# A change to a kernel

A Trainium2 kernel in raw Bass. Each change is traced through the code before it is run; then its result is given, and at the end why.

## The inputs

From the reference program:

~~~python
kernel_name = 'mk_prb_d1_jaxref_r4_de8ee5'
~~~

The reference program's inputs, by name, type and shape:

~~~text
L0_attn_X: float32 [8, 512, 256]
L0_attn_Wq: float32 [16, 256, 128]
L0_attn_bq: float32 [16, 128]
L0_attn_Wk: float32 [16, 256, 128]
L0_attn_bk: float32 [16, 128]
L0_attn_Wv: float32 [16, 256, 64]
L0_attn_bv: float32 [16, 64]
L0_attn_Wo: float32 [1024, 256]
L0_attn_bo: float32 [256]
L0_attn_gamma: float32 [256]
L0_attn_beta: float32 [256]
L0_attn_lam: float32 []
L0_ffn_switch_w: float32 [256, 8]
L0_ffn_switch_b: float32 [8]
L0_ffn_w1: float32 [8, 256, 1024]
L0_ffn_b1: float32 [8, 1024]
L0_ffn_w2: float32 [8, 1024, 256]
L0_ffn_b2: float32 [8, 256]
~~~

## The kernel

This version passes the check below. Parts that the changes do not touch are left out, as marked.

~~~python
from contextlib import ExitStack
import concourse.bass as bass
from concourse import mybir
F32 = mybir.dt.float32
F32R = mybir.dt.float32r
I32 = mybir.dt.int32
U32 = mybir.dt.uint32
ALU = mybir.AluOpType
ACT = mybir.ActivationFunctionType
AXX = mybir.AxisListType.X
P, LOG_P = 128, 7
B, S, E = 8, 512, 256
H, D = 16, 64
T = B * S
NT = T // P
KT = E // P
EPS = 1e-5
SCALE = float(D) ** -0.5
OUT_SCALE = 1.0 - 0.8
NE, F = 8, 1024
FT = F // P
FFN_TILE = 256
FFN_TILES = (T + NE * (FFN_TILE - 1)) // FFN_TILE
SLOTS = FFN_TILES * FFN_TILE
FS = FFN_TILE // P
MAXT = T // FFN_TILE
PAIRS = H // 2
QT = S // P
# ... lines 29 to 37 left out
MOMENT_STEPS, RECIPROCAL_STEP = 9, 5
def moments_first(nc, step, stats, mom):
    v = nc.vector
    mean, dif, ve, rec = (mom[:, k, :] for k in (0, 2, 3, 4))
    v.tensor_tensor(mean, stats[:, :, 1], stats[:, :, 4], ALU.add)
    v.tensor_tensor(dif, stats[:, :, 1], stats[:, :, 4], ALU.subtract)
    step(v.tensor_tensor(ve, stats[:, :, 2], stats[:, :, 5], ALU.add))
    v.tensor_scalar(mean, mean, 0.5, None, ALU.mult)
    v.tensor_scalar(dif, dif, 0.5, None, ALU.mult)
    step(v.tensor_scalar(ve, ve, 1.0 / E, EPS, ALU.mult, ALU.add))
    step(v.tensor_tensor(dif, dif, dif, ALU.mult))
    step(v.tensor_tensor(ve, ve, dif, ALU.add))
    step(v.reciprocal(rec, ve))
def moments_second(nc, dve, step, mom, s_root, roots):
    v = nc.vector
    rstd, dif, ve, root = (mom[:, k, :] for k in (1, 2, 3, 5))
    dve.wait_ge(s_root, roots)
    step(v.tensor_tensor(dif, root, root, ALU.mult))
    step(v.tensor_tensor(dif, dif, ve, ALU.mult))
    step(v.tensor_scalar(dif, dif, -0.5, 1.5, ALU.mult, ALU.add))
    step(v.tensor_tensor(rstd, root, dif, ALU.mult))
GROUP = 2 * P
GROUPS = T // GROUP
TURNS = ((0, 2), (2, 9), (9, 16))
# ... lines 62 to 68 left out
FIRST_SHIFT = MOMENT_STEPS + 1
def front_stage(nc, ins, wp_d, xn_d, oW_d, oP_d, consts, slot_u, prob, tile_expert, token, ahead, s_ost):
    with ExitStack() as ctx:
        def sb(name, shape, dt=F32):
            return ctx.enter_context(nc.sbuf_tensor(name, shape, dt))
        def ps(name, shape):
            return ctx.enter_context(nc.psum_tensor(name, shape, F32))
        def sem(name):
            return ctx.enter_context(nc.semaphore(name))
# ... lines 78 to 114 left out
        moment_tiles, (ex,) = then([(f"stats{i}", [P, c, 6], F32) for i, c in enumerate(counts)]
                                + [(f"mom{i}", [P, 7, c], F32) for i, c in enumerate(counts)],
                                [("e", [P, EX, 2, S], F32)])
        stats, mom = moment_tiles[0:len(TURNS)], moment_tiles[len(TURNS):]
# ... lines 119 to 121 left out
        (xin,), pTs = then([("xin", [P, NT, E], F32)],
# ... lines 123 to 127 left out
        tiles, tile_end, base = sb("tiles", [P, NE]), sb("tile_end", [P, NE]), sb("base", [P, NE])
# ... lines 129 to 136 left out
        s_const, s_sw, s_bias = sem("n_const"), sem("n_sw"), sem("n_bias")
        s_x = [sem(f"n_x{n}") for n in range(GROUPS)]
        s_xst, s_stat, s_m, s_root, s_xn = sem("n_xst"), sem("n_stat"), sem("n_mom"), sem("n_root"), sem("n_xn")
        s_xnd = sem("n_xnd")
        s_xtr, s_xT, s_swhi, s_swlo = sem("n_xtr"), sem("n_xT"), sem("n_swhi"), sem("n_swlo")
        s_raw, s_rawv = [sem(f"w_raw{a}") for a in range(2)], [sem(f"w_rawv{a}") for a in range(2)]
        s_wvhi, s_wvlo = sem("w_vhi"), sem("w_vlo")
        s_wqs = sem("w_qs")
        s_wqhi, s_wqlo, s_wst = sem("w_qhi"), sem("w_qlo"), [sem(f"w_st{j}") for j in range(2)]
        s_ones, s_slots, s_hot, s_table, s_token, s_hot_dve = (sem(f"r_{x}") for x in ("ones", "slots", "hot", "table", "token", "hot_dve"))
        s_marks = sem("r_marks")
        s_lg, s_rd, s_re, s_rank, s_route = sem("r_lg"), sem("r_dve"), sem("r_exp"), sem("r_rank"), sem("r_route")
        s_w, s_wv = [sem(f"a_w{j}") for j in range(2)], [sem(f"a_wv{a}") for a in range(2)]
        s_dup = [[sem(f"a_dup{j}{u}") for u in range(2)] for j in range(2)]
        s_xhi, s_xlo = sem("a_xhi"), sem("a_xlo")
        s_proj, s_hi, s_lo, s_vp, s_v = sem("a_proj"), sem("a_hi"), sem("a_lo"), sem("a_vp"), sem("a_v")
        s_score, s_max, s_exp = sem("a_score"), sem("a_max"), sem("a_exp")
        s_rec, s_e2, s_comb = sem("a_rec"), sem("a_e2"), sem("a_comb")
        s_tr, s_pT, s_pv, s_ohi, s_o = sem("a_tr"), sem("a_pT"), sem("a_pv"), sem("a_ohi"), sem("a_o")
        s_lam, s_bq = sem("a_lam"), sem("a_bq")
# ... lines 157 to 181 left out
        def one_hot(engine, c, s_done):
            engine.tensor_scalar(low_hot_of(c), marks[:, 0:P], line[:, c:c + 1], None, ALU.is_equal)
            engine.tensor_scalar(high_hot[:, c, :], marks[:, P:P + SC], column[:, c:c + 1],
                                 consts[:, C_TOKEN + c:C_TOKEN + c + 1], ALU.is_equal, ALU.mult).then_inc(s_done, 1)
# ... lines 186 to 205 left out
        def normed(n):
            if n in ACT_GROUPS:
                return s_xn, 2 * ACT_GROUPS.index(n) + 2
            return s_xnd, 2 * DVE_GROUPS.index(n) + 2
# ... lines 210 to 214 left out
        def _(sp):
# ... lines 216 to 284 left out
            for n in range(9, GROUPS):
# ... lines 286 to 333 left out
        def _(pool):
            def split_x(quarter):
# ... lines 336 to 342 left out
                nc.gpsimd.tensor_tensor(xl[:, :, quarter * P:(quarter + 1) * P], x, hi.bitcast(F32), ALU.subtract
                                        ).then_inc(s_xlo, 1)
            def low_v(pair):
                pool.wait_ge(s_wvhi, pair + 1)
                nc.gpsimd.tensor_tensor(wv_of(pair, 1), wv_of(pair, 1, wv_raw), wv_of(pair, 0).bitcast(F32),
                                        ALU.subtract).then_inc(s_wvlo, 1)
            def store_xn(n):
                pool.wait_ge(*normed(n))
                pool.dma_start(xn_v[n], xin[:, 2 * n:2 * n + 2, :]).then_inc(s_xst, 16)
            def low_qk(pair, half):
                pool.wait_ge(s_wqhi, 2 * pair + half + 1)
                j, a, b = pair % 2, half * HALF, (half + 1) * HALF
                nc.gpsimd.tensor_tensor(w[j][:, 1, a:b], raw[j][:, a:b], w[j][:, 0, a:b].bitcast(F32),
                                        ALU.subtract).then_inc(s_wqlo, 1)
            for e in range(NE):
                last_op = nc.gpsimd.memset(weight[:, e:e + 1], float(NE - e))
            last_op.then_inc(s_ones, 1)
            low_qk(0, 0)
            pool.wait_ge(s_xhi, 1)
            nc.gpsimd.tensor_tensor(xl[:, :, 0:S], xT[:, :, 0:S], xh[0][:, :, :].bitcast(F32), ALU.subtract
# ... lines 363 to 366 left out
            nc.gpsimd.tensor_tensor(wv[0][:, 1, :, 2 * P:WVC], sw[:, :, :], wv[0][:, 0, :, 2 * P:WVC].bitcast(F32),
                                    ALU.subtract).then_inc(s_swlo, 1)
# ... lines 369 to 373 left out
            for n in range(7, GROUPS):
                store_xn(n)
            for g in range(STEPS):
# ... lines 377 to 382 left out
                nc.gpsimd.tensor_scalar(e2, e2, rrec[:, g % 4, 1:2], lam[:, 0:1], ALU.mult, ALU.mult).then_inc(s_e2, 1)
# ... lines 384 to 407 left out
            for s in range(FS):
                ahead.gather(pool, 1, s)
        @block.scalar
        def _(act):
# ... lines 412 to 426 left out
            def root(i):
                act.wait_ge(s_m, FIRST_SHIFT * i + RECIPROCAL_STEP)
                nc.scalar.activation(mom[i][:, 5, :], mom[i][:, 4, :], ACT.Sqrt).then_inc(s_root, 1)
            def normalise(n):
                i = turn_of(n)
                act.wait_ge(s_m, FIRST_SHIFT * (i + 1))
                for s in range(2):
                    c = 2 * (n - TURNS[i][0]) + s
                    tile = xin[:, 2 * n + s, :]
                    nc.scalar.activation(tile, tile, ACT.Identity, bias=mom[i][:, 6, c:c + 1],
                                         scale=mom[i][:, 1, c:c + 1]).then_inc(s_xn, 1)
# ... lines 438 to 451 left out
            def copy_pT(g):
                pair, st = g // TPP, g % TPP
                act.wait_ge(s_tr, g + 1)
                if g == 0:
                    act.wait_ge(s_xst, 16 * GROUPS)
# ... lines 457 to 468 left out
            root(0)
# ... lines 470 to 481 left out
            root(1)
# ... lines 483 to 494 left out
            root(2)
# ... lines 496 to 505 left out
            for n in range(11, GROUPS):
                evacuate(n)
            for g in range(STEPS):
# ... lines 509 to 516 left out
                for m in range(2):
# ... lines 518 to 524 left out
                    nc.scalar.activation(ex[:, g % EX, m, :], p_score[g % 2][:, m, :], ACT.Exp,
                                         bias=nmax[:, g % 2, m:m + 1],
                                         accum_out=rsum[:, g % 4, m:m + 1]).then_inc(s_exp, 1)
# ... lines 528 to 563 left out
        def _(dve):
            vec = nc.vector
            done = {i: 0 for i in range(len(TURNS))}
            def step_of(i):
                def step(ins_):
                    done[i] += 1
                    ins_.then_inc(s_m, 1)
                    dve.wait_ge(s_m, FIRST_SHIFT * i + done[i])
                return step
            def statistics(i):
                a, b = TURNS[i]
                for n in range(a, b):
                    dve.wait_ge(s_x[n], 16)
                    for s in range(2):
                        vec.bn_stats(stats[i][:, 2 * (n - a) + s, :], xin[:, 2 * n + s, :]).then_inc(s_stat, 1)
                dve.wait_ge(s_stat, 2 * b)
                moments_first(nc, step_of(i), stats[i], mom[i])
            def shift_and_scale(i):
                step = step_of(i)
                moments_second(nc, dve, step, mom[i], s_root, i + 1)
                step(vec.scalar_tensor_tensor(out=mom[i][:, 6, :], in0=mom[i][:, 0, :], scalar=-1.0,
                                              in1=mom[i][:, 1, :], op0=ALU.mult, op1=ALU.mult))
            def normalise(n):
                i = turn_of(n)
                for s in range(2):
                    c = 2 * (n - TURNS[i][0]) + s
                    tile = xin[:, 2 * n + s, :]
                    vec.tensor_scalar(tile, tile, mom[i][:, 0, c:c + 1], mom[i][:, 1, c:c + 1],
                                      ALU.subtract, ALU.mult).then_inc(s_xnd, 1)
            def routing():
                done = [0]
                def step(ins_):
                    done[0] += 1
                    ins_.then_inc(s_rd, 1)
                def ready():
                    dve.wait_ge(s_rd, done[0])
                dve.wait_ge(s_lg, NT)
                step(vec.tensor_reduce(col[:, :], lg[:, :, :], AXX, ALU.max))
                yield
                ready()
                step(vec.tensor_tensor(lg[:, :, :], lg[:, :, :], col[:, :].unsqueeze(2).to_broadcast(tne),
                                       ALU.subtract))
# ... lines 606 to 610 left out
                step(vec.tensor_reduce(den[:, :], exr[:, :, :], AXX, ALU.add))
                yield
                ready()
                step(vec.reciprocal(prob[:, :], den[:, :]))
                yield
                dve.wait_ge(s_ones, 2)
                step(vec.tensor_tensor(exr[:, :, :], oh[:, :, :], weight[:, :].unsqueeze(1).to_broadcast(tne),
                                       ALU.mult))
                yield
                ready()
                step(vec.tensor_reduce(col[:, :], exr[:, :, :], AXX, ALU.max))
                yield
                ready()
                step(vec.tensor_tensor(oh[:, :, :], exr[:, :, :], col[:, :].unsqueeze(2).to_broadcast(tne),
                                       ALU.is_equal))
                yield
                assert done[0] == ONEHOT
                dve.wait_ge(s_rank, 1)
                cnt = pC.rearrange("p t e -> p e t")
                for e in range(NE):
                    last_op = vec.tensor_tensor_scan(inc[:, e, :], ones[:, 0:NT], cnt[:, e, :], 0.0,
                                                     ALU.mult, ALU.add)
                step(last_op)
                yield
                ready()
                step(vec.tensor_tensor(exc[:, :, :], inc[:, :, :], cnt, ALU.subtract))
                yield
                ready()
                step(vec.tensor_tensor(lg[:, :, :], pR, exc[:, :, :].rearrange("p e t -> p t e"), ALU.add))
                yield
                em = [P, NE, MAXT]
                step(vec.tensor_tensor(more, inc[:, :, NT - 1:NT].to_broadcast(em),
                                       consts[:, C_J:C_J + MAXT].unsqueeze(1).to_broadcast(em), ALU.is_gt))
                yield
                ready()
                step(vec.tensor_reduce(tiles[:, :], more, AXX, ALU.add))
                yield
                ready()
                step(vec.tensor_tensor_scan(tile_end[:, :], ones[:, 0:NE], tiles[:, :], 0.0, ALU.mult, ALU.add))
                yield
                ready()
                step(vec.tensor_tensor(base[:, :], tile_end[:, :], tiles[:, :], ALU.subtract))
                yield
                ready()
                step(vec.tensor_scalar(base[:, :], base[:, :], float(FFN_TILE), None, ALU.mult))
                yield
                ready()
                step(vec.tensor_tensor(lg[:, :, :], lg[:, :, :], base[:, :].unsqueeze(1).to_broadcast(tne), ALU.add))
                yield
                ready()
                step(vec.tensor_tensor(lg[:, :, :], lg[:, :, :], oh[:, :, :], ALU.mult))
                yield
                ready()
                step(vec.tensor_reduce(col[:, :], lg[:, :, :], AXX, ALU.add))
# ... lines 665 to 675 left out
                vec.scalar_tensor_tensor(out=line[:, :], in0=column[:, :], scalar=-float(P), in1=col[:, :],
                                         op0=ALU.mult, op1=ALU.add).then_inc(s_slots, 1)
                yield
                fe = [P, FFN_TILES, NE]
                step(vec.tensor_tensor(past, tile_end[:, :].unsqueeze(1).to_broadcast(fe),
                                       consts[:, C_T:C_T + FFN_TILES].unsqueeze(2).to_broadcast(fe), ALU.is_le))
                yield
                ready()
                step(vec.tensor_reduce(te_f[:, :], past, AXX, ALU.add))
# ... lines 685 to 691 left out
            def low_part(pair, what):
# ... lines 693 to 696 left out
                vec.scalar_tensor_tensor(out=parts[what[0]][u][:, 1, :], in0=bank_of(pair, what)[:, :], scalar=b,
                                         in1=parts[what[0]][u][:, 0, :].bitcast(F32),
                                         op0=ALU.add, op1=ALU.subtract).then_inc(s_lo, 1)
            def add_bv(n):
# ... lines 701 to 704 left out
                rows = bv[:, 2 * P * (it % QT):2 * P * (it % QT + 1)]
                banks = v_banks(n)
                if not with_logits(n):
                    vec.tensor_tensor(v[it % 2][:, 2 * half:2 * half + 2, :],
                                      banks[0][0].rearrange("p (t d) -> p t d", d=2 * P),
                                      rows.unsqueeze(1).to_broadcast([P, 2, 2 * P]), ALU.add).then_inc(s_v, 1)
                    return
                for s, (bank, o) in enumerate(banks):
                    t = n // PAIRS * QT + 2 * half + s
                    vec.tensor_tensor(lg[:, t, :], bank[:, 2 * P:WVC], swb[:, :], ALU.add).then_inc(s_lg, 1)
                    last_op = vec.tensor_tensor(v[it % 2][:, 2 * half + s, :], bank[:, 0:2 * P], rows, ALU.add)
                last_op.then_inc(s_v, 1)
            def reciprocals(g):
                dve.wait_ge(s_exp, 2 * g + 2)
                vec.reciprocal(rrec[:, g % 4, :], rsum[:, g % 4, :]).then_inc(s_rec, 1)
            def combine(g):
# ... lines 721 to 724 left out
                vec.scalar_tensor_tensor(out=pm[:, g % 4, :], in0=ex[:, g % EX, 0, :], scalar=rrec[:, g % 4, 0:1],
                                         in1=ex[:, g % EX, 1, :], op0=ALU.mult, op1=ALU.add).then_inc(s_comb, 1)
            def low_o(pair):
                dve.wait_ge(s_ohi, parted(pair))
                vec.tensor_tensor(oT[:, 1, :], p_pv[:, :], oT[:, 0, :].bitcast(F32), ALU.subtract
                                  ).then_inc(s_o, 1)
# ... lines 731 to 737 left out
            vec.tensor_scalar(bias[:, :, 0:2], bias[:, :, 0:2], SCALE, None, ALU.mult).then_inc(s_bq, 1)
            vec.tensor_scalar(lam[:, :], lam[:, :], -1.0, None, ALU.mult).then_inc(s_lam, 1)
# ... lines 740 to 745 left out
            for n in range(9, GROUPS):
# ... lines 747 to 750 left out
            for g in range(STEPS):
# ... lines 752 to 755 left out
                vec.tensor_reduce(nmax[:, g % 2, :], p_score[g % 2][:, :, :], AXX, ALU.max,
# ... lines 757 to 766 left out
                if st == 2 and pair >= 2 and not whole(pair - 2):
                    low_o(pair - 2)
# ... lines 769 to 780 left out
            assert next(route_on, "over") == "over"
# ... lines 782 to 785 left out
            def w1_low(n):
                for k in range(KT):
                    dve.wait_ge(ahead.s_w1hi, KT * n + k + 1)
                    w1p = ahead.tiles["w1p"][n]
                    vec.tensor_tensor(w1p[:, 1, k, :], ahead.tiles["w1"][n][:, k, :], w1p[:, 0, k, :].bitcast(F32),
                                      ALU.subtract).then_inc(ahead.s_w1lo, 1)
            w1_low(0)
            low_o(NPAIRS - 2)
            dve.wait_ge(ahead.s_xhi, 1)
            vec.tensor_tensor(ahead.xsp[0][:, 1, :, :], ahead.p_x[0][:, :, :], ahead.xsp[0][:, 0, :, :].bitcast(F32),
                              ALU.subtract).then_inc(ahead.s_xlo, 1)
            w1_low(1)
        @block.tensor
        def _(pe):
            def transpose_x(n):
                pe.wait_ge(*normed(n))
                if n >= 4:
                    pe.wait_ge(s_xT, n - 3)
                for k in range(KT):
                    for s in range(2):
                        last_op = nc.tensor.transpose(pX[n % 4][:, k, s * P:(s + 1) * P],
                                                      xin[:, 2 * n + s, k * P:(k + 1) * P], ident)
                last_op.then_inc(s_xtr, 1)
# ... lines 809 to 814 left out
            def project(pair, what):
# ... lines 816 to 839 left out
                for k in range(KT):
                    for c, (a, b) in enumerate(((0, 0), (0, 1), (1, 0))):
                        last_op = nc.tensor.matmul(bank[:, :], weights(j, a, what[0], u, k), x_part(batch, b, k, 0, S),
                                                   start=(k == 0 and c == 0), stop=(k == KT - 1 and c == 2))
                last_op.then_inc(s_proj, 1)
            def values(n):
# ... lines 846 to 858 left out
                for s, (bank, o) in enumerate(v_banks(n)):
                    c = (2 * half + s) * P
                    for k in range(KT):
                        for i, (a, b) in enumerate(((0, 0), (0, 1), (1, 0))):
                            last_op = nc.tensor.matmul(bank[:, o:o + columns], x_part(batch, a, k, c, c + P),
                                                       wv[it % 2][:, b, k, 0:columns],
                                                       start=(k == 0 and i == 0), stop=(k == KT - 1 and i == 2))
                last_op.then_inc(s_vp, 1)
            def scores(g):
# ... lines 868 to 873 left out
                for m in range(2):
                    for part in range(2):
                        last_op = nc.tensor.matmul(p_score[g % 2][:, m, :],
                                                   qs[j][u][:, m, qt * P:(qt + 1) * P], ks[j][u][:, m, part, :],
                                                   start=(part == 0), stop=(part == 1))
                last_op.then_inc(s_score, 1)
            def transposes(g):
# ... lines 881 to 885 left out
                for k in range(QT):
                    last_op = nc.tensor.transpose(p_tr[:, k, :], pm[:, g % 4, k * P:(k + 1) * P], ident)
                last_op.then_inc(s_tr, 1)
            def times_v(pair, key_tiles):
# ... lines 890 to 897 left out
                for k in key_tiles:
                    for u in range(2):
                        c = j * P + u * D
                        last_op = nc.tensor.matmul(p_pv[u * D:(u + 1) * D, :], v[it % 2][:, k, c:c + D],
                                                   pT[j][u][:, k, :], start=(k == 0), stop=(k == QT - 1))
                if key_tiles[-1] == QT - 1:
                    last_op.then_inc(ahead.s_last_pv if pair == NPAIRS - 1 else s_pv, 1)
            def find_tokens(quarter):
# ... lines 906 to 910 left out
                for c in range(NT // 4 * quarter, NT // 4 * (quarter + 1)):
                    last_op = nc.tensor.matmul(p_token, low_hot_of(c), high_hot[:, c, :],
                                               start=(c == 0), stop=(c == NT - 1))
                if quarter == 3:
                    last_op.then_inc(s_table, 1)
            def first_transposes():
                pe.wait_ge(s_token, 1)
                pe.wait_ge(ahead.landed["xs"][0], 16 * FS)
                for k in range(KT):
                    for s in range(FS):
                        last_op = nc.tensor.transpose(ahead.p_x[0][:, k, s * P:(s + 1) * P],
                                                      ahead.tiles["xs"][0][s][:, k * P:(k + 1) * P], ident)
                last_op.then_inc(ahead.s_tr, 1)
# ... lines 924 to 934 left out
            for n in range(11, GROUPS):
                transpose_x(n)
            pe.wait_ge(s_xT, GROUPS)
# ... lines 938 to 964 left out
class Ahead:
    def __init__(self, nc, ins, xn_d, tile_expert, token, oT, warm, sem):
        sems = {k: [sem(f"f_{k}{j}") for j in range(2)] for k in ("xs", "w1", "w2", "b1", "b2")}
        self.oT, self.warm = oT, warm
        self.s_tr, self.s_xhi, self.s_xlo = sem("f_tr"), sem("f_xhi"), sem("f_xlo")
        self.s_w1hi, self.s_w1lo = sem("f_w1hi"), sem("f_w1lo")
        self.s_last_pv, self.s_last_hi, self.s_last_lo = sem("a_last_pv"), sem("a_last_hi"), sem("a_last_lo")
        self.nc, self.ins, self.xn_d, self.tile_expert, self.token, self.landed = nc, ins, xn_d, tile_expert, token, sems
        self.rest = [P, FS * 2 * E + 2 * FT + 2 * E]
        self.p_last = None
        with ExitStack() as early:
            def two(name, shape, dt=F32):
                return [early.enter_context(nc.sbuf_tensor(f"{name}_{j}", shape, dt)) for j in range(2)]
            self.tiles = {"w1p": two("w1p", [P, 2, KT, F], F32R), "w1": two("w1", [P, KT, F]),
                          "w2": two("w2", [P, FT, E])}
            self.tiles["xs"] = [two(f"xs{j}", [P, E]) for j in range(FS)]
            self.tiles["b1"], self.tiles["b2"] = two("b1", [P, FT]), two("b2", [P, E])
            two("w2p_place", [P, 2, FT, E])
            self.xsp = two("xsp", [P, 2, KT, FFN_TILE], F32R)
        with ExitStack() as early:
            for bank in range(6):
                early.enter_context(nc.psum_tensor(f"bank{bank}", [P, S], F32))
            self.p_x = [early.enter_context(nc.psum_tensor(f"p_x{j}", [P, KT, FFN_TILE], F32)) for j in range(2)]
# ... lines 988 to 995 left out
    def gather(self, pool, n, s):
        c = n * FS + s
        pool.indirect_dma_start(
            out=self.tiles["xs"][n % 2][s][:, :], out_offset=None, in_=self.xn_d,
            in_offset=bass.IndirectOffsetOnAxis(ap=self.token[:, c:c + 1], axis=0)
        ).then_inc(self.landed["xs"][n % 2], 16)
def ffn_and_output_stage(nc, ins, ys_d, oW_d, oP_d, consts, tile_expert, slot_u, prob, ahead, s_oT, out):
    with ExitStack() as ctx:
        def sb(name, shape, dt=F32):
            return ctx.enter_context(nc.sbuf_tensor(name, shape, dt))
        def ps(name, shape):
            return ctx.enter_context(nc.psum_tensor(name, shape, F32))
        def sem(name):
# ... lines 1009 to 1014 stand in the diff
            with ExitStack() as early:
                was = [early.enter_context(nc.sbuf_tensor(*x)) for x in first]
            return was, [ctx.enter_context(nc.sbuf_tensor(*x)) for x in second]
        w1p, w1, w2, b1, b2, xs = (ahead.tiles[k] for k in ("w1p", "w1", "w2", "b1", "b2", "xs"))
        sb("w1p_home", [P, 2, KT, F])
        op0 = sb("op0", o_shape, F32R)
        of = [sb(f"of{c}", [P, WHOLE, G]) for c in range(2)]
        sb("of_home", [P, 2 * (KT * F - WHOLE * G)])
        op1 = sb("op1", o_shape, F32R)
        sb("loads_home", ahead.rest)
        w2p = [sb(f"w2p_{j}", [P, 2, FT, E], F32R) for j in range(2)]
        xsp, p_x = ahead.xsp, ahead.p_x
        sb("xsp_home", [P, 2, 2, KT, FFN_TILE])
        (h,), acc = then([("h", [P, HG, 2, FFN_TILE], F32)], [(f"acc{r}", [P, 2, E], F32) for r in range(R)])
        hp0 = sb("hp0", [P, 2, FT, FFN_TILE], F32R)
        (hp1,), (op2,) = then([("hp1", [P, 2, FT, FFN_TILE], F32R)], [("op2", o_shape, F32R)])
        hp, op = [hp0, hp1], [op0, op1, op2]
        y = [sb(f"y{j}", [P, FS, E]) for j in range(2)]
        wo, wop = sb("wo", [P, PAIRS, E]), sb("wop", [P, 2, PAIRS, E], F32R)
        BO_LOW = 32
        rows, bo_rows, bop = sb("rows", [P, 3, E]), sb("bo_rows", [P, E]), sb("bop", [P, E], F32R)
        ones, ones_r = sb("out_ones", [P, P]), sb("ones_r", [P, P], F32R)
# ... lines 1037 to 1044 stand in the diff
        p_o = p_x + [ps(f"p_o{a}", [P, 2, E]) for a in range(2)]
        ps("p_x_home", [P, 2 * S])
        def sems(name):
            return [sem(f"{name}{j}") for j in range(2)]
        s_xs, s_w1, s_w2, s_b1, s_b2 = (ahead.landed[k] for k in ("xs", "w1", "w2", "b1", "b2"))
# ... lines 1050 to 1059 stand in the diff
        s_hhi, s_hlo = sem("f_hhi"), sem("f_hlo")
        s_w2hi, s_w2lo, s_w2lo_dve = sem("f_w2hi"), sem("f_w2lo"), sem("f_w2lo_dve")
        ident = consts[:, C_ID:C_ID + P]
        ys_v = ys_d.rearrange("(n s p) e -> n p s e", s=FS, p=P)
        THREE = ((0, 0), (0, 1), (1, 0))
        X_AT, HALF_F = 1, FT // 2
        LOOPED = FFN_TILES - 1
        assert LOOPED % 2 == 0 and LOOPED >= 6
        def op_free(engine, n):
            if n == 0:
                engine.wait_ge(s_h, HG * (FFN_TILES - 1))
            elif n == 1:
# ... lines 1072 to 1075 left out
            else:
                engine.wait_ge(s_oy, n - OPS + 1)
# ... lines 1078 to 1090 left out
        def turns(body, before_last=None, after_third=None):
            def run(engine):
# ... lines 1093 to 1096 left out
                with engine.Fori(1, LOOPED // 2 - 1) as i:
# ... lines 1098 to 1106 left out
        def _(sp):
# ... lines 1108 to 1129 left out
            def store(n, j):
                sp.wait_ge(s_yb, n + 1)
                sp.dma_start(ys_v[bass.ds(n, 1)].rearrange("a p s e -> (a p) s e"), y[j][:, :, :]
                             ).then_inc(s_st[j], 16)
# ... lines 1134 to 1137 left out
            def load_x(n):
                if n >= R:
                    sp.wait_ge(s_out, 2 * (n - R) + 2)
                sp.dma_start(x[n % R][:, :, :], x_v[n]).then_inc(s_x[n % R], 16)
# ... lines 1142 to 1146 left out
            def load_parts(n):
                op_free(sp, n)
                for c in range(2):
                    sp.dma_start(op[n % OPS][:, c, WHOLE:PAIRS, :].bitcast(F32), oP_v[:, c, :, n * G:(n + 1) * G]
                                 ).then_inc(s_op[n % OPS], 16)
            def first_of_output():
                sp.dma_start(wo[:, :, :], ins["wo"]).then_inc(s_wo, 16)
                sp.dma_start(rows[:, :, :], ins["out_rows"]).then_inc(s_rows_in, 16)
                sp.wait_ge(s_oT, 16 * B * PAIRS)
                for n in range(R):
# ... lines 1157 to 1167 left out
            def store_out(n):
                sp.wait_ge(s_out, 2 * n + 2)
                sp.dma_start(out_v[n], acc[n % R][:, :, :]).then_inc(s_ost[n % R], 16)
            for n in range(GROUPS):
                if n + OPS < GROUPS:
                    load_whole(n + OPS)
                    load_parts(n + OPS)
                if n >= 2:
                    store_out(n - 2)
                    if n - 2 + R < GROUPS:
                        load_x(n - 2 + R)
            store_out(GROUPS - 2)
            store_out(GROUPS - 1)
            for r in range(R):
                sp.wait_ge(s_ost[r], 16 * (GROUPS // R))
            sp.wait_ge(s_st[0], 16 * (LOOPED // 2 + 1))
            sp.wait_ge(s_st[1], 16 * (LOOPED // 2))
        @block.gpsimd
        def _(pool):
            nc.gpsimd.memset(ones[:, :], 1.0).then_inc(s_ones, 1)
            nc.gpsimd.memset(bo_rows[:, :], 0.0).then_inc(s_ones, 1)
            def gather(n):
                pool.wait_ge(s_tr, n - 1)
                for s in range(FS):
                    ahead.gather(pool, n, s)
            for n in range(FFN_TILES):
# ... lines 1194 to 1199 left out
                nc.gpsimd.tensor_tensor(w2p[j][:, 1, 0:f, :], w2[j][:, 0:f, :], w2p[j][:, 0, 0:f, :].bitcast(F32),
                                        ALU.subtract).then_inc(s_w2lo, 1)
            def add_beta(n):
                pool.wait_ge(s_x[n % R], 16 * (n // R + 1))
                nc.gpsimd.tensor_tensor(x[n % R][:, :, :], x[n % R][:, :, :],
                                        beta.unsqueeze(1).to_broadcast([P, 2, E]), ALU.add).then_inc(s_xb, 1)
            def fetch(n):
                r = n % R
                if n >= R:
                    pool.wait_ge(s_base, 2 * (n - R) + 2)
# ... lines 1210 to 1216 left out
            for n in range(R):
                add_beta(n)
            pool.wait_ge(s_st[0], 16 * (LOOPED // 2 + 1))
            pool.wait_ge(s_st[1], 16 * (LOOPED // 2))
            for n in range(GROUPS):
                fetch(n)
                if n >= R:
                    add_beta(n)
        @block.scalar
        def _(act):
# ... lines 1227 to 1231 left out
            def body(t):
# ... lines 1233 to 1243 left out
                                             bias=b1[j][:, f:f + 1]).then_inc(s_gelu, 1)
                    act.wait_ge(s_gelu, n * FT + 2 * g + 2)
                    nc.scalar.copy(hp[j][:, 0, 2 * g:2 * g + 2, :], h[:, g, :, :]).then_inc(s_hhi, 1)
                    if g == X_AT and t.first():
                        x_high(1, 1, True)
                if t.has(1) and not t.first():
                    x_high(n + 1, 1 - j, not t.after(1))
                if not t.first():
                    act.wait_ge(s_w2[j], 16 * (t.half + 1))
                    nc.scalar.copy(w2p[j][:, 0, :, :], w2[j][:, :, :]).then_inc(s_w2hi, 1)
                if t.exact and n == 1:
                    act.wait_ge(ahead.s_last_pv, 1)
# ... lines 1256 to 1264 stand in the diff
                act.wait_ge(s_bo, 2)
                nc.scalar.copy(bop[:, :], bo_rows[:, :]).then_inc(s_wohi, 1)
            def high_o(n):
                act.wait_ge(s_of[n % 2], 16 * (n // 2 + 1))
                op_free(act, n)
                nc.scalar.copy(op[n % OPS][:, 0, 0:WHOLE, :], of[n % 2][:, :, :]).then_inc(s_ohi, 1)
            turns(body, after_third=output_weights)(act)
# ... lines 1272 to 1283 stand in the diff
            def x_low(n, j):
                dve.wait_ge(s_xhi, n + 1)
                v.tensor_tensor(xsp[j][:, 1, :, :], p_x[j][:, :, :], xsp[j][:, 0, :, :].bitcast(F32),
                                ALU.subtract).then_inc(s_xlo, 1)
            def w1_high(n, j, half, k, fresh):
                if k == 0:
                    dve.wait_ge(s_w1[j], 16 * (half + 1))
                    if not fresh:
                        dve.wait_ge(s_h, HG * (n - 1))
                v.tensor_copy(w1p[j][:, 0, k, :], w1[j][:, k, :]).then_inc(s_w1hi, 1)
            def w1_low(n, j, k):
                dve.wait_ge(s_w1hi, KT * n + k + 1)
                v.tensor_tensor(w1p[j][:, 1, k, :], w1[j][:, k, :], w1p[j][:, 0, k, :].bitcast(F32),
                                ALU.subtract).then_inc(s_w1lo, 1)
            def add_b2(n, j, half, fresh):
                dve.wait_ge(s_y, n + 1)
                dve.wait_ge(s_b2[j], 16 * (half + 1))
                if not fresh:
                    dve.wait_ge(s_st[j], 16 * half)
                v.tensor_tensor(y[j][:, :, :], p_y[j][:, :, :], b2[j][:, :].unsqueeze(1).to_broadcast([P, FS, E]),
                                ALU.add).then_inc(s_yb, 1)
            def body(t):
                n, j = t.n, t.j
                if t.first():
# ... lines 1308 to 1310 left out
                    v.tensor_tensor(w2p[0][:, 1, :, :], w2[0][:, :, :], w2p[0][:, 0, :, :].bitcast(F32), ALU.subtract
# ... lines 1312 to 1317 left out
                for g in range(HG):
# ... lines 1319 to 1321 left out
                    v.tensor_tensor(hp[j][:, 1, 2 * g:2 * g + 2, :], h[:, g, :, :],
                                    hp[j][:, 0, 2 * g:2 * g + 2, :].bitcast(F32), ALU.subtract).then_inc(s_hlo, 1)
# ... lines 1324 to 1328 left out
                        else:
                            w1_low(n + 1, 1 - j, g - KT)
                if t.has(1) and not t.first():
                    x_low(n + 1, 1 - j)
                if t.exact and n == 1:
                    dve.wait_ge(ahead.s_last_hi, 1)
                    v.tensor_tensor(ahead.oT[:, 1, :], ahead.p_last[:, :], ahead.oT[:, 0, :].bitcast(F32), ALU.subtract
                                    ).then_inc(ahead.s_last_lo, 1)
                if t.after(1):
                    add_b2(n - 1, 1 - j, t.half_before, not t.after(3))
            assert HG == 2 * KT
# ... lines 1340 to 1346 stand in the diff
                                bop[BO_LOW:BO_LOW + 1, :].bitcast(F32), ALU.subtract).then_inc(s_bo, 1)
                v.tensor_tensor(wop[:, 1, :, :], wo[:, :, :], wop[:, 0, :, :].bitcast(F32), ALU.subtract
                                ).then_inc(s_wolo, 1)
            def low_o(n):
                dve.wait_ge(s_ohi, n + 1)
                v.tensor_tensor(op[n % OPS][:, 1, 0:WHOLE, :], of[n % 2][:, :, :],
                                op[n % OPS][:, 0, 0:WHOLE, :].bitcast(F32), ALU.subtract).then_inc(s_olo, 1)
            turns(body, after_third=output_weights)(dve)
            dve.wait_ge(s_w2hi, FFN_TILES)
            v.tensor_tensor(w2p[0][:, 1, HALF_F:FT, :], w2[0][:, HALF_F:FT, :], w2p[0][:, 0, HALF_F:FT, :].bitcast(F32),
                            ALU.subtract).then_inc(s_w2lo_dve, 1)
            for n in range(OPS):
                low_o(n)
            add_b2(FFN_TILES - 1, 0, LOOPED // 2, False)
            def base(n):
                r = n % R
                dve.wait_ge(s_ff[r], 32 * (n // R + 1))
                dve.wait_ge(s_xb, n + 1)
                for s in range(2):
# ... lines 1366 to 1414 stand in the diff
                pe.wait_ge(s_xs[j], 16 * FS * (half + 1))
                if not fresh:
                    pe.wait_ge(s_xlo, n - 1)
                for k in range(KT):
                    for s in range(FS):
                        last_op = nc.tensor.transpose(p_x[j][:, k, s * P:(s + 1) * P],
                                                      xs[j][s][:, k * P:(k + 1) * P], ident)
                last_op.then_inc(s_tr, 1)
            def hidden(t):
                n, j = t.n, t.j
                pe.wait_ge(s_xlo, n + 1)
                pe.wait_ge(s_w1lo, KT * (n + 1))
                for g in range(HG):
                    if t.after(1) or g >= 2:
                        pe.wait_ge(s_gelu, (n * HG + g - 1) * 2)
                    for f in range(2 * g, 2 * g + 2):
                        for k in range(KT):
                            for c, (a, b) in enumerate(THREE):
                                last_op = nc.tensor.matmul(
                                    p_h[g % 2][:, f % 2, :], w1p[j][:, a, k, f * P:(f + 1) * P], xsp[j][:, b, k, :],
                                    start=(k == 0 and c == 0), stop=(k == KT - 1 and c == 2))
                    last_op.then_inc(s_h, 1)
                    if g == X_AT and t.first():
                        transposes(1, 1, 0, True)
            def outputs(n, j, fresh):
# ... lines 1440 to 1443 left out
                for s in range(FS):
                    for f in range(FT):
                        for c, (a, b) in enumerate(THREE):
                            last_op = nc.tensor.matmul(
                                p_y[j][:, s, :], hp[j][:, a, f, s * P:(s + 1) * P], w2p[j][:, b, f, :],
                                start=(f == 0 and c == 0), stop=(f == FT - 1 and c == 2))
                last_op.then_inc(s_y, 1)
            def body(t):
                hidden(t)
                if t.has(1) and not t.first():
                    transposes(t.n + 1, 1 - t.j, t.half_next, not t.after(1))
                if t.after(1):
                    outputs(t.n - 1, 1 - t.j, not t.after(3))
            turns(body)(pe)
            pe.wait_ge(s_w2lo_dve, 1)
            outputs(FFN_TILES - 1, 0, False)
            pe.wait_ge(s_wohi, 4)
            pe.wait_ge(s_wolo, 1)
            for n in range(GROUPS):
                c, r = n % OPS, n % R
# ... lines 1464 to 1470 stand in the diff
                        for i, (e, f) in enumerate(THREE):
                            last_op = nc.tensor.matmul(
                                p_o[r][:, s, :], op[c][:, e, k, s * P:(s + 1) * P], wop[:, f, k, :],
                                start=False, stop=(k == PAIRS - 1 and i == 2))
                last_op.then_inc(s_oy, 1)
def build(nc, ins, out):
    wp_d = nc.dram_tensor("weight_parts_scratch", [PAIRS, P, 2, WPAIR], F32).ap()
    xn_d = nc.dram_tensor("xn_scratch", [T, E], F32).ap()
    ys_d = nc.dram_tensor("ys_scratch", [SLOTS, E], F32).ap()
    oW_d = nc.dram_tensor("oT_whole_scratch", [WHOLE, P, T], F32).ap()
    oP_d = nc.dram_tensor("oT_parts_scratch", [PAIRS - WHOLE, P, 2, T], F32).ap()
    with ExitStack() as ctx:
        def sb(name, shape, dt=F32):
            return ctx.enter_context(nc.sbuf_tensor(name, shape, dt))
# ... lines 1485 to 1490 left out
        ahead = Ahead(nc, ins, xn_d, tile_expert, token, oT, warm, lambda name: ctx.enter_context(nc.semaphore(name)))
        front_stage(nc, ins, wp_d, xn_d, oW_d, oP_d, consts, slot_u, prob, tile_expert, token, ahead, s_oT)
        ffn_and_output_stage(nc, ins, ys_d, oW_d, oP_d, consts, tile_expert, slot_u, prob, ahead, s_oT, out)
def kernel(L0_attn_X, L0_attn_Wq, L0_attn_bq, L0_attn_Wk, L0_attn_bk, L0_attn_Wv, L0_attn_bv, L0_attn_Wo,
# ... lines 1495 to 1514 left out
    arrays = {
        "x": a(L0_attn_X).reshape(T, E),
# ... lines 1517 to 1527 left out
        "w2": a(L0_ffn_w2).reshape(NE, FT, P, E).transpose(0, 2, 1, 3),
        "b1": a(L0_ffn_b1).reshape(NE, FT, P).transpose(0, 2, 1),
        "b2": np.broadcast_to(a(L0_ffn_b2)[:, None, :], (NE, P, E)),
        "wo": a(L0_attn_Wo).reshape(PAIRS, P, E).transpose(1, 0, 2),
# ... lines 1532 to 1536 left out
    out = nc.dram_tensor("out", [T, E], F32, kind="ExternalOutput").ap()
    build(nc, ins, out)
    r = run_bass_kernel_spmd(nc, [{"in_" + k: x for k, x in arrays.items()}], core_ids=[0])
    return r.results[0]["out"].reshape(B, S, E)
~~~

## The check

Each version is built for the chip and then run in the instruction-level simulator with its race detector on. The run must end, and the outputs must be finite and agree with the reference within bounds. A version can fail by a data race, a semaphore race, a deadlock, NaN or inf, wrong values, a read of memory that it has not written, or a refusal by the build. The simulator fills memory that was never written with NaN and refuses most reads of bytes that still belong to an earlier tile.

## Change 1, to the kernel above

~~~diff
--- before.py
+++ after.py
@@ -1009,6 +1009,8 @@
             return ctx.enter_context(nc.semaphore(name))
         HG = FT // 2
         G, R, GROUPS = 2 * P, 4, T // (2 * P)
+        OUT_TURNS = [(n, n + 1) for n in range(0, GROUPS - 2, 2)] + [(GROUPS - 2,), (GROUPS - 1,)]
+        STEPS_OF_TURN = 6
         OPS = 3
         o_shape = [P, 2, PAIRS, G]
         def then(first, second):
@@ -1037,8 +1039,9 @@
         gamma, beta = rows[:, 1, :], rows[:, 2, :]
         x = [sb(f"x{r}", [P, 2, E]) for r in range(R)]
         ff = [[sb(f"ff{r}{s}", [P, E]) for s in range(2)] for r in range(R)]
-        ostats = [sb(f"ostats{a}", [P, 4, 6]) for a in range(2)]
+        squares = [y[1][:, s, :] for s in range(FS)]
         mom = [sb(f"omom{a}", [P, 6, 4]) for a in range(2)]
+        wo_mean, bo_mean = sb("wo_mean", [P, PAIRS]), sb("bo_mean", [P, 1])
         warm = ahead.warm
         p_h = [ps(f"p_h{a}", [P, 2, FFN_TILE]) for a in range(2)]
         p_y = [ps(f"p_y{j}", [P, FS, E]) for j in range(2)]
@@ -1050,10 +1053,11 @@
         s_st = sems("f_st")
         s_wo, s_rows_in, s_ones, s_scaled = sem("o_wo"), sem("o_rows"), sem("o_ones"), sem("o_scaled")
         s_wohi, s_wolo, s_bo = sem("o_wohi"), sem("o_wolo"), sem("o_bo")
+        s_mean, s_centred = sem("o_mean"), sem("o_centred")
         s_op, s_of = [sem(f"o_op{c}") for c in range(OPS)], [sem(f"o_of{c}") for c in range(2)]
         s_ohi, s_olo = sem("o_hi"), sem("o_lo")
         s_x, s_ff, s_ost = ([sem(f"o_{w}{r}") for r in range(R)] for w in ("x", "ff", "st"))
-        s_oy, s_bn, s_d, s_root = sem("o_y"), sem("o_bn"), sem("o_d"), sem("o_root")
+        s_oy, s_sq, s_d, s_root = sem("o_y"), sem("o_sq"), sem("o_d"), sem("o_root")
         s_xb, s_base, s_t, s_out = sem("o_xb"), sem("o_base"), sem("o_t"), sem("o_out")
         s_h, s_gelu, s_y, s_yb = sem("f_h"), sem("f_gelu"), sem("f_y"), sem("f_yb")
         s_tr, s_xhi, s_xlo, s_w1hi, s_w1lo = ahead.s_tr, ahead.s_xhi, ahead.s_xlo, ahead.s_w1hi, ahead.s_w1lo
@@ -1256,9 +1260,8 @@
                     act.wait_ge(s_oT, 16 * (B * PAIRS - 1))
                     nc.scalar.copy(ahead.oT[:, 0, :], ahead.p_last[:, :]).then_inc(ahead.s_last_hi, 1)
             def output_weights():
-                act.wait_ge(s_wo, 16)
+                act.wait_ge(s_centred, 2)
                 nc.scalar.copy(wop[:, 0, :, :], wo[:, :, :]).then_inc(s_wohi, 1)
-                act.wait_ge(s_rows_in, 16)
                 nc.scalar.copy(bop[:, :], rows[:, 0, :]).then_inc(s_wohi, 1)
                 act.wait_ge(s_ones, 1)
                 nc.scalar.copy(ones_r[:, :], ones[:, :]).then_inc(s_wohi, 1)
@@ -1272,12 +1275,25 @@
             for n in range(OPS):
                 high_o(n)
             nc.scalar.activation(warm[:, :], consts[:, 0:4], ACT.Sqrt)
-            for q in range(GROUPS // 2):
-                for n in (2 * q + OPS, 2 * q + OPS + 1):
-                    if n < GROUPS:
-                        high_o(n)
-                act.wait_ge(s_d, MOMENT_STEPS * q + RECIPROCAL_STEP)
-                nc.scalar.activation(mom[q % 2][:, 5, :], mom[q % 2][:, 4, :], ACT.Sqrt).then_inc(s_root, 1)
+            def square(n, i, k):
+                act.wait_ge(s_oy, n + 1)
+                if n == 0:
+                    act.wait_ge(s_st[1], 16 * (LOOPED // 2))
+                for s in range(2):
+                    if n >= 1:
+                        act.wait_ge(s_sq, 2 * n + s - 1)
+                    nc.scalar.activation(squares[s], p_o[n % R][:, s, :], ACT.Square,
+                                         accum_out=mom[i % 2][:, 0, 2 * k + s:2 * k + s + 1]).then_inc(s_sq, 1)
+            def root(i, c):
+                act.wait_ge(s_d, STEPS_OF_TURN * i + 2)
+                nc.scalar.activation(mom[i % 2][:, 3, 0:c], mom[i % 2][:, 2, 0:c], ACT.Sqrt).then_inc(s_root, 1)
+            for i, groups in enumerate(OUT_TURNS):
+                for k, n in enumerate(groups):
+                    square(n, i, k)
+                    if n == groups[-1]:
+                        root(i, 2 * len(groups))
+                    if n + OPS < GROUPS:
+                        high_o(n + OPS)
         @block.vector
         def _(dve):
             v = nc.vector
@@ -1340,7 +1356,19 @@
             def output_weights():
                 dve.wait_ge(s_rows_in, 16)
                 v.tensor_scalar(rows[:, 1:3, :], rows[:, 1:3, :], OUT_SCALE, None, ALU.mult).then_inc(s_scaled, 1)
+                dve.wait_ge(s_wo, 16)
+                v.tensor_reduce(wo_mean[:, :], wo[:, :, :], AXX, ALU.add).then_inc(s_mean, 1)
+                v.tensor_reduce(bo_mean[:, :], rows[:, 0, :], AXX, ALU.add).then_inc(s_mean, 1)
+                dve.wait_ge(s_mean, 2)
+                v.tensor_scalar(wo_mean[:, :], wo_mean[:, :], 1.0 / E, None, ALU.mult).then_inc(s_mean, 1)
+                v.tensor_scalar(bo_mean[:, :], bo_mean[:, :], 1.0 / E, None, ALU.mult).then_inc(s_mean, 1)
+                dve.wait_ge(s_mean, 4)
+                v.tensor_tensor(wo[:, :, :], wo[:, :, :], wo_mean[:, :].unsqueeze(2).to_broadcast([P, PAIRS, E]),
+                                ALU.subtract).then_inc(s_centred, 1)
+                v.tensor_scalar(rows[:, 0, :], rows[:, 0, :], bo_mean[:, 0:1], None, ALU.subtract
+                                ).then_inc(s_centred, 1)
                 dve.wait_ge(s_wohi, 2)
+                dve.wait_ge(s_centred, 2)
                 dve.wait_ge(s_ones, 2)
                 v.tensor_copy(bo_rows[0:1, :], bop[0:1, :].bitcast(F32)).then_inc(s_bo, 1)
                 v.tensor_tensor(bo_rows[BO_LOW:BO_LOW + 1, :], rows[BO_LOW:BO_LOW + 1, 0, :],
@@ -1366,49 +1394,53 @@
                     v.scalar_tensor_tensor(out=x[r][:, s, :], in0=ff[r][s][:, :],
                                            scalar=prob[:, 2 * n + s:2 * n + s + 1], in1=x[r][:, s, :],
                                            op0=ALU.mult, op1=ALU.add).then_inc(s_base, 1)
-            def normed(n):
-                r, m = n % R, mom[n // 2 % 2]
+            def times_gamma(n):
+                r = n % R
+                dve.wait_ge(s_sq, 2 * n + 2)
                 if n >= R:
                     dve.wait_ge(s_ost[r], 16 * (n // R))
-                for s in range(2):
-                    k = 2 * (n % 2) + s
-                    v.scalar_tensor_tensor(out=acc[r][:, s, :], in0=p_o[r][:, s, :], scalar=m[:, 0, k:k + 1],
-                                           in1=gamma, op0=ALU.subtract, op1=ALU.mult).then_inc(s_t, 1)
-            def result(n):
-                r, m = n % R, mom[n // 2 % 2]
-                dve.wait_ge(s_t, 2 * n + 2)
+                v.tensor_tensor(acc[r][:, :, :], p_o[r][:, :, :], gamma.unsqueeze(1).to_broadcast([P, 2, E]), ALU.mult
+                                ).then_inc(s_t, 1)
+            def result(n, m, k):
+                r = n % R
+                dve.wait_ge(s_t, n + 1)
                 dve.wait_ge(s_base, 2 * n + 2)
                 for s in range(2):
-                    k = 2 * (n % 2) + s
-                    v.scalar_tensor_tensor(out=acc[r][:, s, :], in0=acc[r][:, s, :], scalar=m[:, 1, k:k + 1],
+                    v.scalar_tensor_tensor(out=acc[r][:, s, :], in0=acc[r][:, s, :],
+                                           scalar=m[:, 5, 2 * k + s:2 * k + s + 1],
                                            in1=x[r][:, s, :], op0=ALU.mult, op1=ALU.add).then_inc(s_out, 1)
-            for q in range(GROUPS // 2):
-                a = q % 2
+            for i, groups in enumerate(OUT_TURNS):
+                m = mom[i % 2]
+                total, ve, rec, near, dif, rstd = (m[:, row, 0:2 * len(groups)] for row in range(6))
                 done = [0]
                 def step(ins_):
                     done[0] += 1
                     ins_.then_inc(s_d, 1)
-                    dve.wait_ge(s_d, MOMENT_STEPS * q + done[0])
-                    if done[0] == RECIPROCAL_STEP:
-                        if 2 * q + OPS < GROUPS:
-                            low_o(2 * q + OPS)
-                        base(2 * q)
-                        base(2 * q + 1)
-                for c in range(2):
-                    n = 2 * q + c
-                    dve.wait_ge(s_oy, n + 1)
-                    for s in range(2):
-                        last_op = v.bn_stats(ostats[a][:, 2 * c + s, :], p_o[n % R][:, s, :])
-                    last_op.then_inc(s_bn, 1)
-                dve.wait_ge(s_bn, 2 * q + 2)
-                moments_first(nc, step, ostats[a], mom[a])
-                moments_second(nc, dve, step, mom[a], s_root, q + 1)
-                for c in range(2):
-                    normed(2 * q + c)
-                if 2 * q + OPS + 1 < GROUPS:
-                    low_o(2 * q + OPS + 1)
-                for c in range(2):
-                    result(2 * q + c)
+                    dve.wait_ge(s_d, STEPS_OF_TURN * i + done[0])
+                last = groups[-1]
+                for n in groups[:-1]:
+                    times_gamma(n)
+                    if n > 0:
+                        base(n)
+                    if n + OPS < GROUPS:
+                        low_o(n + OPS)
+                dve.wait_ge(s_sq, 2 * last + 2)
+                step(v.tensor_scalar(ve, total, 1.0 / E, EPS, ALU.mult, ALU.add))
+                step(v.reciprocal(rec, ve))
+                times_gamma(last)
+                if i == 0:
+                    base(0)
+                base(last)
+                if last + OPS < GROUPS:
+                    low_o(last + OPS)
+                dve.wait_ge(s_root, i + 1)
+                step(v.tensor_tensor(dif, near, near, ALU.mult))
+                step(v.tensor_tensor(dif, dif, ve, ALU.mult))
+                step(v.tensor_scalar(dif, dif, -0.5, 1.5, ALU.mult, ALU.add))
+                step(v.tensor_tensor(rstd, near, dif, ALU.mult))
+                assert done[0] == STEPS_OF_TURN
+                for k, n in enumerate(groups):
+                    result(n, m, k)
         @block.tensor
         def _(pe):
             def transposes(n, j, half, fresh):
@@ -1464,7 +1496,7 @@
                 pe.wait_ge(s_op[c], 32 * (n // OPS + 1))
                 pe.wait_ge(s_olo, n + 1)
                 if n >= R:
-                    pe.wait_ge(s_t, 2 * (n - R) + 2)
+                    pe.wait_ge(s_t, n - R + 1)
                 for s in range(2):
                     nc.tensor.matmul(p_o[r][:, s, :], ones_r[:, :], bop[:, :], start=True, stop=False)
                     for k in range(PAIRS):
~~~

### Trace

1. The diff, hunk by hunk.
- Hunk 1: adds `OUT_TURNS` = (0,1),(2,3),…,(12,13),(14,),(15,), nine turns, and `STEPS_OF_TURN = 6`.
- Hunk 2: drops `ostats`; `squares` aliases `y[1][:, s, :]`; adds `wo_mean` [128,8] and `bo_mean` [128,1].
- Hunk 3: adds `s_mean` and `s_centred`; `s_bn` becomes `s_sq`.
- Hunk 4: ACT `output_weights` waits on `s_centred` 2 in place of `s_wo` and `s_rows_in`.
- Hunk 5: ACT gains `square` (reads `p_o`, writes `squares` and `mom[:, 0]`) and `root` (row 2 to row 3); `high_o` moves.
- Hunk 6: DVE centres `wo` and `rows[:, 0, :]` in place.
- Hunk 7: DVE gains `times_gamma`, `result` reading row 5, and a six-step turn on `s_d`.
- Hunk 8: the PE slot wait becomes `s_t >= n - R + 1`.

2. Space and operands. SBUF gains 36 bytes a partition and loses `ostats`; one semaphore is renamed and two are added. The Square reads PSUM on ACT, with `accum_out` as in the Exp. `times_gamma` has one PSUM input. All of these are legal for their engines.

3. Centring. Can ACT and DVE deadlock in `output_weights`? DVE waits on `s_rows_in` and `s_wo`, both DMAs, then increments `s_centred` twice before `dve.wait_ge(s_wohi, 2)`. ACT waits on `s_centred` 2 and then increments `s_wohi`. No cycle forms. The `s_mean` waits at 2 and 4 fence each read-after-write. The scaling writes `rows[:, 1:3]` while the reduce reads row 0, so they are disjoint. `dve.wait_ge(s_centred, 2)` precedes DVE's later reads of `rows` and `wo`. Subtracting each row's mean over E makes o·Wo+bo zero-mean, so the sum of squares divided by E is the variance.

4. The alias `squares = y[1]`. FFN_TILES = (4096+8·255)//256 = 23, so LOOPED = 22. Tiles 1,3,…,21 use `y[1]`: eleven stores, 176 = `16 * (LOOPED // 2)`, which `square(0)` waits for. The last `add_b2(FFN_TILES - 1, 0, …)` writes `y[0]`. For n≥1, the wait `s_sq >= 2n+s-1` is the count reached by the previous write of `squares[s]`: n=1 gives 1 and 2; n=15 gives 29 and 30. The write-after-write is fenced.

5. PSUM banks. `p_o[r]` is [128,2,256] fp32, 2 KiB, one bank. The Trainium skill page "PSUM — Partial Sum Buffer" states that ScalarE and VectorE reads of one bank collide. `times_gamma(n)` waits on `s_sq >= 2n+2`, so both squares are complete first. PE rewrites slot r at n+4 after `s_t >= n+1`; there is one increment per group, so this covers the DVE read and, through `s_sq`, the ACT reads. `square(n)` waits on `s_oy >= n+1`. The three engines take the bank in turn.

6. `mom` row 0, written by `square` in turn i+2 and read by `ve` in turn i. No `s_d` wait sits in `square`. ACT has passed `root(i+1)` with `s_d >= 6(i+1)+2`, above the 6i+1 of the `ve` read. For i=0, the wait is 8 against 1; for i=6, 44 against 37. In the other direction, `dve.wait_ge(s_sq, 2 * last + 2)` precedes `ve`. Both sides close.

7. Rows 2 and 3. `root(i)` waits on 6i+2, the reciprocal. It overwrites row 3, read at steps up to 6(i−2)+6, which is lower. DVE rewrites `rec` in turn i+2 after `s_root >= i+1` in turn i. The single-group turns use c=2 and k=0, matching `0:2 * len(groups)` and `2 * k + s`. Columns 2:4 are not read there.

8. Row 5. `result` in turn i reads `rstd` after the step-6 wait. Turn i+2 rewrites it. Does DVE observe `s_out` between? There is no direct wait. For i=0, `times_gamma(4)` waits on `s_ost[0] >= 16`, which follows `s_out >= 2`. `times_gamma(5)` waits on `s_ost[1] >= 16`, which follows `s_out >= 4`. Both precede the `rstd` step of turn 2. For turn 7 (group 14, `mom[1]`), the earlier readers are `result(10)` and `result(11)`, and `s_ost[2] >= 48` covers only group 10. `result(11)` reads columns 2:4, and turn 7 writes 0:2, so these are disjoint. For turn 8 (group 15, `mom[0]`, columns 0:2), the reader is `result(12)`, and `s_ost[3] >= 48` covers `s_out >= 24`, group 11 only. The next step takes this case.

9. Turn 8 writes `mom[0][:, 5, 0:2]`; `result(12)` increments `s_out` to 25 and 26. These DVE waits between are traced one by one.
- `s_ost[2] >= 48` (turn 7) gives `s_out` 22; `s_ost[3] >= 48` gives 24.
- `base(15)` waits on `s_xb >= 16`; `add_beta(15)` follows `load_x(15)`, which waits on `s_out >= 24`.
- `s_sq >= 32` follows PE group 15, which waits on `s_t >= 12`, `s_olo` 16 and `s_op`. `load_parts(15)` is issued at SP trip 12, before `store_out(10)`. `low_o(15)` is issued in turn 6 before `result(12)`.

No chain names `s_out` 26. What remains is the same engine: eleven `s_d` self-waits on later DVE instructions lie between, in turns 7 and 8. The Trainium skill page "VectorE: DVE Perf Modes" states that each op drains before the next issues, except that a next op that is not held starts earlier, and its staleness warning is only of read-after-write. A read by `result(12)` cannot see a write issued after later DVE ops have signalled completion, so on the chip the write-after-read is ordered. Whether the detector credits the completion of a later instruction, the Trainium skill does not say. The kept code relies on it in a printed place: `last_op.then_inc` covers earlier transposes and `bn_stats` reads. The replaced code also wrote `mom` row 1 in turn q+2 with `normed` issued afterwards. The hazard is closed by the later completions on DVE's in-order queue.

10. Liveness on ACT, DVE and PE. `high_o(n+3)` follows `square(n)`. `op_free` waits on `s_oy >= n+1`, which is already met. `s_of` follows `load_whole(n+3)`, whose lines are left out. It reuses `of[(n+1)%2]`, read by `low_o(n+1)`, which DVE issues around group n−2. PE group 3 needs `low_o(3)`, issued after `times_gamma(0)`, which needs `high_o(3)`, issued after `square(0)`. In turn 0, ACT runs `square(1)`, then `root(0)` at `s_d` 2. DVE reaches this after `low_o(3)` and `s_sq` 4, and neither depends on `root(0)`. `low_o(4)` needs `high_o(4)`, which follows `root(0)`. Each wait is met upstream.

11. Liveness on SP and Pool. SP trip 2 issues `load_parts(5)` (`s_oy` 3), then `store_out(0)`. `load_whole(5)` needs at most `low_o(3)`. Trip 3 loads group 6, needing at most `low_o(4)` from turn 0 and `s_oy` 4, then `store_out(1)`. In turn 1, `base(2)` precedes `low_o(5)`; `fetch(2)` has no `s_base` wait. In turn 2, `base(4)` needs `load_x(4)` from trip 2 and `fetch(4)` at `s_base` 2. `base(5)` needs `load_x(5)` from trip 3. `base` runs in the order 0,1,…,15, once each, with `base(0)` under `i == 0`. The `s_base` counts keep their meaning. `s_d` totals 54 and `s_root` 9.

12. Weighing. No certain fault was found. The algebra is exact up to rounding, and no wait cycle appears in the printed lines. The riskiest new accesses are the ACT read of `p_o`, closed by `dve.wait_ge(s_sq, 2 * n + 2)`, and the turn-8 rewrite of `rstd`, which rests on same-engine order through the `s_d` self-waits. A data race there is the main possible fault. The forecast is a pass.

Verdict before the run: it passes the check (chance of passing: 77 in 100).

### Result

The version passed the check. It also gave the right result on a Trainium2 chip.

## Why change 1 passed

A near version failed with a data race:

~~~text
PsumBankConflict: PSUM bank conflict (core 0): Activation READ(p_x0) and the earlier DVE READ(p_x0) both use PSUM bank 6, partitions 0-31, and nothing orders them: the earlier instruction is DVE instruction #2324 and engine Activation is only synchronized with DVE instructions through #2320.
Prior Instruction I-24026 : DVE TensorTensor wait:S[o_y]>=1 out=[dt.float32@acc0_set:[[512, 128], [1, 512]]] in=[dt.float32@p_x0_set:[[512, 128], [1, 512]], dt.float32@rows_set+256:[[768, 128], [0, 2], [1, 256]]] op=AluOpType.mult  update:S[o_t]++1
[cut]
~~~

From that version to this one:

~~~diff
--- before.py
+++ after.py
@@ -1397,5 +1397,5 @@
             def times_gamma(n):
                 r = n % R
-                dve.wait_ge(s_oy, n + 1)
+                dve.wait_ge(s_sq, 2 * n + 2)
                 if n >= R:
                     dve.wait_ge(s_ost[r], 16 * (n // R))
@@ -1418,18 +1418,20 @@
                     ins_.then_inc(s_d, 1)
                     dve.wait_ge(s_d, STEPS_OF_TURN * i + done[0])
-                for n in groups:
+                last = groups[-1]
+                for n in groups[:-1]:
                     times_gamma(n)
-                    if n != groups[-1] and n + OPS < GROUPS:
-                        if n >= 2:
-                            base(n)
+                    if n > 0:
+                        base(n)
+                    if n + OPS < GROUPS:
                         low_o(n + OPS)
-                dve.wait_ge(s_sq, 2 * groups[-1] + 2)
+                dve.wait_ge(s_sq, 2 * last + 2)
                 step(v.tensor_scalar(ve, total, 1.0 / E, EPS, ALU.mult, ALU.add))
                 step(v.reciprocal(rec, ve))
-                for n in groups:
-                    if not (n >= 2 and n != groups[-1] and n + OPS < GROUPS):
-                        base(n)
-                if groups[-1] + OPS < GROUPS:
-                    low_o(groups[-1] + OPS)
+                times_gamma(last)
+                if i == 0:
+                    base(0)
+                base(last)
+                if last + OPS < GROUPS:
+                    low_o(last + OPS)
                 dve.wait_ge(s_root, i + 1)
                 step(v.tensor_tensor(dif, near, near, ALU.mult))
@@ -1496,5 +1498,4 @@
                 if n >= R:
                     pe.wait_ge(s_t, n - R + 1)
-                    pe.wait_ge(s_sq, 2 * (n - R) + 2)
                 for s in range(2):
                     nc.tensor.matmul(p_o[r][:, s, :], ones_r[:, :], bop[:, :], start=True, stop=False)
~~~

The riskiest place is `p_o[r]`, shape [128, 2, 256] fp32, which is 2048 bytes a partition, one whole bank. The change gives it two readers: `square` on ACT and `times_gamma` on DVE. The deciding rule is in the Trainium skill page "PSUM — Partial Sum Buffer": two engines on one bank and quadrant at once collide, reads against reads included. The message agrees with it.

The line that holds is `dve.wait_ge(s_sq, 2 * n + 2)` in `times_gamma`. Each group's two squares increment `s_sq` once each, so the DVE read follows both ACT reads. PE's `pe.wait_ge(s_t, n - R + 1)` then covers all reads before the bank is rewritten.

The near version had `dve.wait_ge(s_oy, n + 1)` there. The message shows the result: I-24026 is the multiply into `acc0` from `p_x0`, which is `p_o[0]`, waiting only on `o_y>=1`, so it is `times_gamma(0)`. The Activation read of bank 6 is likely `square(0)`, which waits on the same `s_oy` count. Both were released by the matmul and neither waited for the other. The kernel before the change read `p_o` from DVE alone, so `s_oy` was enough.

The trace in hindsight. The forecast was right. Step 5 decided it: one bank, two reading engines, ordered by `s_sq >= 2n+2`. Step 9's count of eleven `s_d` self-waits holds: turn 7 has 6 and turn 8 has 5 before the `rstd` write. One clause of step 9 is false: it says that in the kept code `last_op.then_inc` covers earlier `bn_stats` reads. The `bn_stats` pair under one `last_op` is among the lines that this change removes, and in the kept `statistics` each `bn_stats` carries its own `.then_inc(s_stat, 1)`. The transposes that the clause also names do stand under one `last_op.then_inc`. Steps 10 and 11 rested on the left-out `load_whole`, and step 9 guessed how the detector treats same-engine order. The pass settles that the detector accepted the turn-8 `rstd` rewrite and that no wait cycle arose.

To carry over. When a change adds a second engine that reads a PSUM tile, check that one reader waits on the other's completion semaphore; both waiting on the matmul's semaphore leaves them unordered in the same bank.
